# A change to a kernel

A Trainium2 kernel in raw Bass. Each change is traced through the code before it is run; then its result is given, and at the end why.

## The inputs

From the reference program:

~~~python
kernel_name = 'mk_xattn_ffn_d4_seqx_r8_31d0da'
~~~

The reference program's inputs, by name, type and shape:

~~~text
x: float32 [128, 64, 128]
ctx_768: float32 [128, 64, 96]
L0_xattn_Wq: float32 [128, 1024]
L0_xattn_Wk: float32 [96, 1024]
L0_xattn_Wv: float32 [96, 1024]
L0_xattn_Wo: float32 [1024, 128]
L0_xattn_bo: float32 [128]
L0_ffn_shared_w1: float32 [256, 128]
L0_ffn_shared_w2: float32 [128, 256]
L0_ffn_expert_w1: float32 [8, 256, 128]
L0_ffn_expert_w2: float32 [8, 128, 256]
L0_ffn_router_w: float32 [8, 128]
L0_ffn_ln_gamma: float32 [128]
L0_ffn_ln_beta: float32 [128]
L1_xattn_Wq: float32 [128, 128]
L1_xattn_bq: float32 [128]
L1_xattn_Wk: float32 [96, 128]
L1_xattn_bk: float32 [128]
L1_xattn_Wv: float32 [96, 128]
L1_xattn_bv: float32 [128]
L1_xattn_Wo: float32 [128, 128]
L1_xattn_bo: float32 [128]
L1_ffn_w1: float32 [128, 512]
L1_ffn_b1: float32 [512]
L1_ffn_w2: float32 [512, 128]
L1_ffn_b2: float32 [128]
L2_xattn_Wq: float32 [128, 1024]
L2_xattn_Wk: float32 [96, 1024]
L2_xattn_Wv: float32 [96, 1024]
L2_xattn_Wo: float32 [1024, 128]
L2_xattn_bo: float32 [128]
L2_ffn_m1: float32 [128, 64]
L2_ffn_m2: float32 [64, 8, 64]
L2_ffn_mb: float32 [8, 64]
L2_ffn_w1: float32 [128, 8, 64]
L2_ffn_w2: float32 [64, 8, 128]
L2_ffn_b2: float32 [128]
L3_xattn_w_q: float32 [128, 1024]
L3_xattn_w_k: float32 [96, 1024]
L3_xattn_w_v: float32 [96, 1024]
L3_xattn_w_out: float32 [1024, 128]
L3_xattn_b_out: float32 [128]
L3_ffn_gate_w: float32 [8, 128]
L3_ffn_experts_gate_up: float32 [8, 352, 128]
L3_ffn_experts_down: float32 [8, 128, 176]
L3_ffn_shared_gate_w: float32 [352, 128]
L3_ffn_shared_up_w: float32 [352, 128]
L3_ffn_shared_down_w: float32 [128, 352]
L3_ffn_shared_expert_gate_w: float32 [1, 128]
~~~

## The kernel

This version passes the check below. Parts that the changes do not touch are left out, as marked.

~~~python
from contextlib import ExitStack
import numpy as np
import concourse.bass as bass
from concourse import mybir
F32 = mybir.dt.float32
F32R = mybir.dt.float32r
ALU = mybir.AluOpType
ACT = mybir.ActivationFunctionType
AX = mybir.AxisListType
P = 128
D = 128
CTX = 96
SEQ = 64
NT = 64
G = 4
NG = NT // G
GT = G * P
EPS = 1e-5
class Core:
    def __init__(self, nc, ctx, dram):
        self.nc, self.dram = nc, dram
        def sb(name, shape, dt=F32):
            return ctx.enter_context(nc.sbuf_tensor(name, shape, dt))
# ... lines 24 to 27 left out
        self.xT = [sb(f"xT{s}", [P, GT]) for s in range(2)]
# ... lines 29 to 33 left out
        self.ident = sb("ident", [P, P])
# ... lines 35 to 37 left out
        self.bank = [ctx.enter_context(nc.psum_tensor(f"bank{i}", [P, 512], F32)) for i in range(8)]
# ... lines 39 to 44 left out
    def sb(name, shape, dt=F32):
        return stack.enter_context(nc.sbuf_tensor(name, shape, dt))
    def sem(name):
        taken.append(nc.alloc_semaphore(name))
        return taken[-1]
    return sb, sem
def normalise_group(nc, dve, c, j, xh_ready, xt_done):
    dve.wait_ge(xt_done, j)
    for t in range(G):
        last = nc.vector.tensor_scalar(c.xh[:, t, :], c.x[:, j * G + t, :], c.stats[:, j * G + t, 0:1],
                                       c.rstd[:, bass.ds(j * G + t, 1)], ALU.subtract, ALU.mult)
    last.then_inc(xh_ready, 1)
def transpose_group(nc, pe, c, bank, j, xh_ready, xt_done):
    pe.wait_ge(xh_ready, j + 1)
    for t in range(G):
        last = nc.tensor.transpose(bank[:, t * P:(t + 1) * P], c.xh[:, t, :], c.ident[:, :])
    last.then_inc(xt_done, 1)
def keep_transposed(nc, act, c, bank, j, slot, xt_done, xT_ready, affine=None):
    act.wait_ge(xt_done, j + 1)
    if affine is None:
        nc.scalar.activation(c.xT[slot][:, :], bank[:, :], ACT.Copy).then_inc(xT_ready, 1)
    else:
        nc.scalar.activation(c.xT[slot][:, :], bank[:, :], ACT.Identity, scale=affine[:, 0:1], bias=affine[:, 1:2])\
            .then_inc(xT_ready, 1)
# ... lines 69 to 80 left out
def sweep(engine, group):
    group(0, 0, True)
    with engine.Fori(0, NG // 2 - 1) as j:
        group(2 * j + 1, 1, False)
        group(2 * j + 2, 0, False)
    group(NG - 1, 1, False)
def take_stats(nc, dve, c, i, bn_done, stats_done):
    nc.vector.memset(c.spacer[:, :], 0.0)
    for t in range(G):
        last = nc.vector.bn_stats(c.bn[:, t, :], c.x[:, i * G + t, :])
# ... lines 91 to 94 left out
        last = nc.vector.bn_aggr(c.group_stats[:, t, :], c.bn[:, t, :])
    last.then_inc(stats_done, 1)
    dve.wait_ge(stats_done, i + 1)
    nc.vector.tensor_copy(c.stats[:, bass.ts(i, G), :], c.group_stats[:, :, :])
def load_stream(c):
    nc = c.nc
    with ExitStack() as st:
        _, sem = phase(nc, st)
        x_in = [sem(f"x_in{q}") for q in range(4)]
        ident_in, pad_set = sem("ident_in"), sem("pad_set")
        bn_done, stats_done = sem("ld_bn_done"), sem("ld_stats_done")
        with nc.Block() as block:
            @block.sync
            def _(sp):
# ... lines 109 to 111 left out
                sp.dma_start(c.ident[:, :], c.dram["ident"]).then_inc(ident_in, 16)
# ... lines 113 to 126 left out
def token_scales(c, tag, twice=False):
    nc = c.nc
    r = c.rstd[:, 0:NT]
    with ExitStack() as st:
        sb, sem = phase(nc, st)
        first = sb(f"first{tag}", [P, NT])
        sums_ready, root_ready, chain = sem(f"var_eps{tag}"), sem(f"root{tag}"), sem(f"chain{tag}")
        with nc.Block() as block:
# ... lines 135 to 140 left out
            def _(dve):
                count = [0]
                def link(ins):
                    count[0] += 1
                    ins.then_inc(chain, 1)
                    dve.wait_ge(chain, count[0])
                for n in range(1 + twice):
# ... lines 148 to 154 left out
                    dve.sem_inc(sums_ready, 1)
# ... lines 156 to 163 left out
class Softmax:
# ... lines 165 to 172 left out
        self.s_bank, self.pt_bank, self.o_bank = c.bank[2:4], c.bank[4], c.bank[7]
# ... lines 174 to 177 left out
    def start(self, pe):
        pe.sem_inc(self.S_done, 2)
        pe.sem_inc(self.O_done, 2)
        for free_at_first in (self.dA_kept, self.dB_kept, self.out_read):
            pe.sem_inc(free_at_first, 1)
# ... lines 183 to 198 left out
    def output(self, pe, i, k):
        n = i * self.KS + k
        pe.wait_ge(self.dA_kept, n + 2)
        pe.wait_ge(self.dB_kept, n + 2)
        if k == 0:
            pe.wait_ge(self.out_read, i + 1)
        for t in range(G):
            for h in range(2):
                last = self.c.nc.tensor.matmul(self.o_bank[:, t * D:(t + 1) * D], self.diag[:, k % 2, t, h, :],
                                               self.values[:, k % 2, t, h, :], start=(k == 0 and t == 0 and h == 0),
                                               stop=(k == self.KS - 1 and t == G - 1 and h == 1),
                                               skip_group_check=True)
        last.then_inc(self.O_done, 1)
    def keep_diag_first(self, act, i, k):
# ... lines 213 to 215 left out
        self.c.nc.scalar.activation(self.diag[0:SEQ, k % 2, :, :, 0:SEQ],
                                    self.pt_bank[0:SEQ, :].rearrange("p (t h q) -> p t h q", t=G, h=2),
                                    ACT.Copy).then_inc(self.dA_kept, 1)
# ... lines 219 to 233 left out
    def maxima(self, dve, i, k):
        dve.wait_ge(self.S_done, i * self.KS + k + 3)
        self.c.nc.vector.tensor_reduce(self.neg_max[:, k % 2, :],
                                       self.s_bank[k % 2][:, :].rearrange("p (b q) -> p b q", b=8),
                                       axis=AX.X, op=ALU.max, negate=True).then_inc(self.max_ready, 1)
# ... lines 239 to 247 left out
def load_context(sp, c, ct, ct_in, users_done, per_group, extra):
    for j in range(2):
        sp.dma_start(ct[j][0:CTX, :], c.dram["ctxT"][:, j * GT:(j + 1) * GT]).then_inc(ct_in[j], 16)
    with sp.Fori(1, NG // 2) as m:
        for slot in range(2):
            j = 2 * m + slot
            sp.wait_ge(users_done, (j - 1) * per_group + extra)
            sp.dma_start(ct[slot][0:CTX, :], c.dram["ctxT"][:, bass.ts(j, GT)]).then_inc(ct_in[slot], 16)
def split_context(nc, pool, c, ct, ct_hi, ct_lo, j, slot, turn, ct_in, ct_split):
    pool.wait_ge(ct_in[slot], 16 * (turn + 1))
# ... lines 258 to 262 left out
def wide_attention(c, tag, heads, dh, scale):
    nc, dram = c.nc, c.dram
    K, KS, RH = CTX, heads // 2, 4
    with ExitStack() as st:
        sb, sem0 = phase(nc, st)
        sem = lambda name: sem0(f"{name}_{tag}")
# ... lines 269 to 280 left out
        xh_ready, xt_done, xT_ready, xT_split = sem("xh_ready"), sem("xt_done"), sem("xT_ready"), sem("xT_split")
        T_done, V_done = sem("T_done"), sem("V_done")
        tA_kept, tB_kept, vA_kept, vB_kept = (sem(n) for n in ("tA_kept", "tB_kept", "vA_kept", "vB_kept"))
        x_done, bn_done, stats_done = (sem(n) for n in ("x_done", "bn_done", "stats_done"))
        rounds = heads // RH
        with nc.Block() as block:
# ... lines 287 to 302 left out
            def _(pe):
                m.start(pe)
                for free_at_first in (tA_kept, tB_kept, vA_kept, vB_kept):
                    pe.sem_inc(free_at_first, 1)
# ... lines 307 to 318 left out
                def output(i, k):
                    pe.wait_ge(vA_kept, i * KS + k + 2)
                    pe.wait_ge(vB_kept, i * KS + k + 2)
                    m.output(pe, i, k)
                def group(i, slot, first):
                    for k in range(KS):
                        n = i * KS + k
                        before = (i, k - 1) if k else (i - 1, KS - 1)
# ... lines 327 to 329 left out
                        if k == KS - 1:
                            pe.wait_ge(xT_ready, i + 2)
# ... lines 332 to 359 left out
            def _(act):
                for r in range(rounds):
                    act.wait_ge(folded, r + 1)
                    hs = slice(r * RH, (r + 1) * RH)
                    nc.scalar.activation(A_hi[:, hs, :], c.bank[2 * r][:, 0:RH * K].rearrange("p (h k) -> p h k", h=RH),
                                         ACT.Copy, scale=scale).then_inc(hi_kept, 1)
                    nc.scalar.activation(M_hi[:, hs, :], c.bank[2 * r + 1][0:K, :].rearrange("p (h d) -> p h d", h=RH),
                                         ACT.Copy).then_inc(hi_kept, 1)
                keep_transposed(nc, act, c, t_bank[0], 0, 0, xt_done, xT_ready)
                def group(i, slot, first):
                    for k in range(KS):
                        n = i * KS + k
                        act.wait_ge(T_done, 2 * n + 1)
                        act.wait_ge(m.S_done, n + 1)
                        nc.scalar.activation(tT[:, k % 2, 0, :], t_bank[0][0:K, :], ACT.Copy).then_inc(tA_kept, 1)
                        act.wait_ge(V_done, 2 * n + 1)
                        act.wait_ge(m.O_done, n + 1)
                        nc.scalar.activation(m.values[:, k % 2, 0:2, :, :].rearrange("p t h d -> p (t h d)"),
                                             v_bank[0][:, :], ACT.Copy).then_inc(vA_kept, 1)
                        if k or not first:
                            m.keep_diag_first(act, *((i, k - 1) if k else (i - 1, KS - 1)))
                        if k == KS - 2:
                            keep_transposed(nc, act, c, t_bank[0], i + 1, 1 - slot, xt_done, xT_ready)
                        m.exponentials(act, i, k)
# ... lines 384 to 386 left out
            def _(dve):
                normalise_group(nc, dve, c, 0, xh_ready, xt_done)
                for r in range(rounds):
                    hs = slice(r * RH, (r + 1) * RH)
                    dve.wait_ge(hi_kept, 2 * r + 1)
                    nc.vector.scalar_tensor_tensor(out=A_lo[:, hs, :].rearrange("p h k -> p (h k)"),
                                                   in0=c.bank[2 * r][:, 0:RH * K], scalar=scale,
                                                   in1=A_hi[:, hs, :].bitcast(F32).rearrange("p h k -> p (h k)"),
                                                   op0=ALU.mult, op1=ALU.subtract).then_inc(lo_kept, 1)
# ... lines 396 to 401 left out
                def add_output(i):
                    dve.wait_ge(m.O_done, (i + 1) * KS + 2)
                    xg = c.x[:, bass.ts(i, G), :]
                    nc.vector.tensor_tensor(xg, m.o_bank[:, :].rearrange("p (t d) -> p t d", t=G), xg, ALU.add)\
                        .then_inc(m.out_read, 1)
                def finish(i):
                    xg = c.x[:, bass.ts(i, G), :]
                    dve.wait_ge(m.out_read, i + 2)
                    nc.vector.tensor_tensor(xg, xg, bo[:, :].unsqueeze(1).to_broadcast([P, G, D]), ALU.add)\
                        .then_inc(x_done, 1)
                    dve.wait_ge(x_done, i + 1)
                    take_stats(nc, dve, c, i, bn_done, stats_done)
                def group(i, slot, first):
# ... lines 415 to 439 left out
def narrow_attention(c, tag, heads, dh, scale):
    nc, dram = c.nc, c.dram
    K, KS = CTX, heads // 2
    with ExitStack() as st:
        sb, sem0 = phase(nc, st)
        sem = lambda name: sem0(f"{name}_{tag}")
# ... lines 446 to 459 left out
        xt_bank, ot_bank, qv_bank, y_bank = c.bank[0], c.bank[1], c.bank[5], c.bank[6]
        w_in, ct_in, ct_split, w_split = sem("w_in"), [sem("ct_in0"), sem("ct_in1")], sem("ct_split"), sem("w_split")
        xh_ready, xt_done, xT_ready, xT_split = sem("xh_ready"), sem("xt_done"), sem("xT_ready"), sem("xT_split")
# ... lines 463 to 465 left out
        OT_done, oT_kept, Y_done, sum_done = (
            sem(n) for n in ("OT_done", "oT_kept", "Y_done", "sum_done"))
        x_done, bn_done, stats_done = (sem(n) for n in ("x_done", "bn_done", "stats_done"))
# ... lines 469 to 478 left out
        with nc.Block() as block:
# ... lines 480 to 485 left out
            def _(pool):
# ... lines 487 to 491 left out
                def group(i, slot, turn):
                    for k in range(KS):
# ... lines 494 to 497 left out
                        for h in range(2):
                            old, new = 2 * ((k - 2) % KS) + h, 2 * k + h
                            v_head = v[slot][:, :, new * dh:(new + 1) * dh]
                            nc.gpsimd.tensor_tensor(m.values[:, k % 2, :, h, new * dh:(new + 1) * dh], v_head, one,
                                                    ALU.mult).then_inc(values_ready, 1)
# ... lines 503 to 509 left out
            def _(pe):
                m.start(pe)
                pe.sem_inc(sum_done, 1)
# ... lines 513 to 531 left out
                def output(i, k):
                    pe.wait_ge(values_ready, 4 * (i * KS + k + 1))
                    m.output(pe, i, k)
# ... lines 535 to 539 left out
                def projection_out(i):
                    pe.wait_ge(oT_kept, i + 1)
                    pe.wait_ge(sum_done, i + 1)
# ... lines 543 to 545 left out
                    last.then_inc(Y_done, 1)
                def group(i, slot, turn):
                    first, more = is_first(i), turn is not None
# ... lines 549 to 576 left out
            def _(act):
                keep_transposed(nc, act, c, xt_bank, 0, 0, xt_done, xT_ready)
                act.wait_ge(w_in, 16 * len(loads))
                def keep_qk(j, slot):
# ... lines 581 to 583 left out
                    nc.scalar.activation(kT[slot][:, :], xt_bank[:, :], ACT.Identity, bias=bk[:, 0:1]).then_inc(k_kept, 1)
                def keep_out(i):
                    act.wait_ge(m.O_done, (i + 1) * KS + 2)
                    nc.scalar.activation(o[:, :], m.o_bank[:, :], ACT.Copy).then_inc(m.out_read, 1)
                def keep_transposed_out(i):
                    act.wait_ge(OT_done, i + 1)
                    nc.scalar.activation(oT[:, :], ot_bank[:, :], ACT.Copy).then_inc(oT_kept, 1)
                def group(i, slot, turn):
                    first, more = is_first(i), turn is not None
                    for k in range(KS):
                        m.exponentials(act, i, k)
                        if k or not first:
                            m.keep_diag_first(act, *((i, k - 1) if k else (i - 1, KS - 1)))
                        if k == 1 and not first:
                            keep_out(i - 1)
                        if k == 2 and not first:
                            keep_transposed_out(i - 1)
                        if k == 3 and more:
                            keep_transposed(nc, act, c, xt_bank, i + 1, 1 - slot, xt_done, xT_ready)
                        if k == 5 and more:
                            keep_qk(i + 1, 1 - slot)
# ... lines 605 to 610 left out
            def _(dve):
# ... lines 612 to 619 left out
                def keep_v(j, slot):
                    dve.wait_ge(V_done, j + 1)
                    nc.vector.tensor_tensor(v[slot][:, :, :], qv_bank[:, :].rearrange("p (t f) -> p t f", t=G),
                                            bv[:, :].unsqueeze(1).to_broadcast([P, G, P]), ALU.add).then_inc(v_kept, 1)
# ... lines 624 to 630 left out
                def add_output(i):
                    dve.wait_ge(Y_done, i + 1)
                    xg = c.x[:, bass.ts(i, G), :]
                    nc.vector.tensor_tensor(xg, y_bank[:, :].rearrange("p (t d) -> p t d", t=G), xg, ALU.add)\
                        .then_inc(sum_done, 1)
                def finish(i):
                    dve.wait_ge(sum_done, i + 2)
                    xg = c.x[:, bass.ts(i, G), :]
                    nc.vector.tensor_tensor(xg, xg, bo[:, :].unsqueeze(1).to_broadcast([P, G, D]), ALU.add)\
                        .then_inc(x_done, 1)
                    dve.wait_ge(x_done, i + 1)
                    take_stats(nc, dve, c, i, bn_done, stats_done)
                def group(i, slot, turn):
                    first, more = is_first(i), turn is not None
# ... lines 645 to 669 left out
class Chain:
    def __init__(self, engine, sem, i, per):
        self.engine, self.sem, self.base, self.per, self.n = engine, sem, i * per, per, 0
    def link(self, ins):
        self.n += 1
        ins.then_inc(self.sem, 1)
        self.engine.wait_ge(self.sem, self.base + self.n)
    def close(self):
        assert self.n == self.per, self.n
class Experts:
    def __init__(self, c, tag, E, F, gated, router_width, chain_length):
        self.c, self.tag, self.E, self.F, self.gated = c, tag, E, F, gated
        self.R, self.chain_length = router_width, chain_length
    def run(self, load_weights, prepare_dve, prepare_pool, prepare_pe, prepare_act, route, weights, affine, row_scale):
        c, tag, E, F, gated, R = self.c, self.tag, self.E, self.F, self.gated, self.R
# ... lines 685 to 689 left out
        sb, sem = self.sb, self.sem
        h = sb(f"h{tag}", [F, NH, GT])
        silu = sb(f"silu{tag}", [F, NB, GT]) if gated else None
        logits = sb(f"logits{tag}", [P, G, R])
# ... lines 694 to 696 left out
        xh_ready, xt_done, xT_ready, xT_split = sem("xh_ready"), sem("xt_done"), sem("xT_ready"), sem("xT_split")
        router_done, logits_kept, shifted_ready, e_ready = (
            sem(n) for n in ("router_done", "logits_kept", "shifted_ready", "e_ready"))
        H_done, silu_done, h_ready, Y_done, Y_read, added, x_done = (
            sem(n) for n in ("H_done", "silu_done", "h_ready", "Y_done", "Y_read", "added", "x_done"))
        part = sb(f"part{tag}", [P, 2, G, D])
        acc = sb(f"acc{tag}", [P, G, D])
        bn_done, stats_done, chain = sem("bn_done"), sem("stats_done"), sem("chain")
        W1_hi, W1_lo, U1_hi, U1_lo, W2, WR = weights
        xt_chunk = C // 2 + 2
        with nc.Block() as block:
# ... lines 708 to 711 left out
            def _(pool):
                prepare_pool(pool)
                pool.sem_inc(Y_read, NY)
                def group(i, slot, first):
                    for ex in range(1, E):
                        pool.wait_ge(Y_read, i * E + ex + 1 + NY)
                        if ex > 1:
                            pool.wait_ge(added, i * (E - 1) + ex - 1)
                        nc.gpsimd.tensor_tensor(acc[:, :, :], acc[:, :, :], part[:, ex % 2, :, :], ALU.add)\
                            .then_inc(added, 1)
                sweep(pool, group)
            @block.tensor
            def _(pe):
                pe.sem_inc(h_ready, NB)
                transpose_group(nc, pe, c, xr_bank, 0, xh_ready, xt_done)
                prepare_pe(pe)
                def output(i, ex):
                    pe.wait_ge(h_ready, i * C + 2 * ex + 2 + NB)
                    behind = 1 if E % 2 and ex == 0 else NY
                    pe.wait_ge(Y_read, i * E + ex - behind + 1 + NY)
                    for t in range(G):
                        for j in range(2):
                            last = nc.tensor.matmul(y_bank[ex % NY][:, t * D:(t + 1) * D],
                                                    h[:, (2 * ex + j) % NH, t * P:(t + 1) * P],
                                                    W2[:, 2 * ex + j, :], start=(t == 0 and j == 0),
                                                    stop=(t == G - 1 and j == 1), skip_group_check=True)
                    last.then_inc(Y_done, 1)
                def group(i, slot, first):
# ... lines 740 to 763 left out
            def _(act):
                prepare_act(act)
                keep_transposed(nc, act, c, xr_bank, 0, 0, xt_done, xT_ready, affine)
                def group(i, slot, first):
# ... lines 768 to 785 left out
            def _(dve):
# ... lines 787 to 789 left out
                def add(i, slot, ex):
                    dve.wait_ge(Y_done, i * E + ex + 1)
# ... lines 792 to 797 left out
                def finish(i, slot):
                    add(i, slot, E - 1)
                    dve.wait_ge(added, (i + 1) * (E - 1))
                    xg = c.x[:, bass.ts(i, G), :]
                    nc.vector.tensor_tensor(xg, acc[:, :, :], xg, ALU.add).then_inc(x_done, 1)
                    dve.wait_ge(x_done, i + 1)
                    take_stats(nc, dve, c, i, bn_done, stats_done)
                def group(i, slot, first):
                    ch = Chain(dve, chain, i, self.chain_length)
# ... lines 807 to 815 left out
                    for n in range(C):
# ... lines 817 to 822 left out
                        if gated:
                            dve.wait_ge(silu_done, i * C + n + 1)
                            nc.vector.tensor_tensor(h[:, n % NH, :], up_bank[n % NB][0:F, :], silu[:, n % NB, :],
                                                    ALU.mult).then_inc(h_ready, 1)
# ... lines 827 to 858 left out
def ternary_moe(c):
    nc, dram = c.nc, c.dram
    E = 9
    x = Experts(c, "M0", E, P, False, 8, 10)
    with ExitStack() as st:
        x.sb, sem0 = phase(nc, st)
        x.sem = sem = lambda name: sem0(f"{name}_M0")
        sb = x.sb
        x.gates, x.top = sb("gatesM0", [P, 2, G, E]), sb("topM0", [P, G])
        order = sb("order8M0", [P, 8])
        probs, eq = sb("probsM0", [P, G, 8]), sb("eqM0", [P, G, 8])
        total, largest, key_max = sb("totalM0", [P, G]), sb("largestM0", [P, G]), sb("key_maxM0", [P, G])
# ... lines 871 to 877 left out
        def load_weights(sp):
# ... lines 879 to 882 left out
            sp.dma_start(order[:, :], dram["first8"]).then_inc(wr_in, 16)
        def prepare_dve(dve):
            count = [0]
            def link(ins):
                count[0] += 1
                ins.then_inc(rounded, 1)
                dve.wait_ge(rounded, count[0])
            for m, rows in ((0, 2 * E), (1, E)):
# ... lines 891 to 911 left out
                nc.vector.tensor_tensor(Q, Q, W, ALU.add).then_inc(quant_ready, 1)
            dve.wait_ge(wr_in, 48)
            nc.vector.memset(x.gates[:, :, :, :], 1.0)
        def prepare_pe(pe):
            for m in range(2):
                pe.wait_ge(quant_ready, m + 1)
                for n in range(2 * E):
# ... lines 919 to 921 left out
                    nc.tensor.transpose(c.bank[k % 2][:, 0:P], quant[:, n, :], c.ident[:, :]).then_inc(w_transposed, 1)
            pe.wait_ge(wr_in, 48)
            pe.wait_ge(w_kept, 4 * E)
        def prepare_act(act):
            for m, W in ((0, W1), (1, W2)):
                for n in range(2 * E):
                    k = m * 2 * E + n
                    act.wait_ge(w_transposed, k + 1)
                    nc.scalar.activation(W[:, n, :], c.bank[k % 2][:, 0:P], ACT.Copy).then_inc(w_kept, 1)
# ... lines 931 to 938 left out
def gated_moe(c):
    nc, dram = c.nc, c.dram
    E, F = 10, 88
    x = Experts(c, "M3", E, F, True, 9, 20)
    with ExitStack() as st:
        x.sb, sem0 = phase(nc, st)
        x.sem = sem = lambda name: sem0(f"{name}_M3")
        sb = x.sb
        x.gates, x.top = sb("gatesM3", [P, 2, G, E]), sb("topM3", [P, G])
        order = sb("order8M3", [P, 8])
        probs, eq = sb("probsM3", [P, G, 8]), sb("eqM3", [P, G, 8])
        sigmoid = sb("sigmoid", [P, G])
        rest, eq2 = sb("restM3", [P, G, 8]), sb("eq2M3", [P, G, 8])
        total, largest, key_max = sb("totalM3", [P, G]), sb("largestM3", [P, G]), sb("key_maxM3", [P, G])
# ... lines 953 to 988 left out
def piecewise_ffn(c):
    nc, dram = c.nc, c.dram
    N, LAG = 4, 3
    with ExitStack() as st:
        sb, sem0 = phase(nc, st)
        sem = lambda name: sem0(f"{name}_P1")
        w1, b1, w2, b2 = sb("pw1", [P, N * P]), sb("pb1", [P, N]), sb("pw2", [P, N, D]), sb("pb2", [P, D])
        shift = sb("pshift", [P, 3])
        hb, u, X, rest = (sb(n, [P, 2, GT]) for n in ("phb", "pu", "pX", "prest"))
        G0, G1, part, h = (sb(n, [P, N, GT]) for n in ("pG0", "pG1", "ppart", "ph"))
        y = sb("py", [P, G, D])
        h_bank, o_bank, xt_bank = c.bank[0:2], c.bank[4:6], c.bank[6]
        w_in, shift_set = sem("w_in"), sem("shift_set")
        xh_ready, xt_done, xT_ready = sem("xh_ready"), sem("xt_done"), sem("xT_ready")
# ... lines 1003 to 1007 left out
        chain, bn_done, stats_done = sem("chain"), sem("bn_done"), sem("stats_done")
        def before(i, n, lag):
            return (i, n - lag) if n >= lag else (i - 1, N + n - lag)
        with nc.Block() as block:
            @block.sync
            def _(sp):
                for dst, name in ((w1[:, :], "L1w1"), (b1[:, :], "L1b1"), (w2[:, :, :], "L1w2"), (b2[:, :], "L1b2")):
                    sp.dma_start(dst, dram[name]).then_inc(w_in, 16)
            @block.gpsimd
            def _(pool):
# ... lines 1018 to 1020 left out
                with pool.Fori(0, NG) as i:
                    for n in range(N):
# ... lines 1023 to 1028 left out
                        nc.gpsimd.tensor_tensor(G1[:, n, :], G1[:, n, :], part[:, n, :], ALU.mult)\
                            .then_inc(product_ready, 1)
            @block.tensor
            def _(pe):
                for two_free in (hb_ready, u_ready, part_ready, out_read):
                    pe.sem_inc(two_free, 2)
                pe.sem_inc(sum_ready, N)
                pe.sem_inc(O_done, N)
                transpose_group(nc, pe, c, xt_bank, 0, xh_ready, xt_done)
                pe.wait_ge(w_in, 64)
                def hidden(i, n, slot):
                    if n == 0:
                        pe.wait_ge(xT_ready, i + 1)
                    pe.wait_ge(hb_ready, i * N + n + 1)
                    nc.tensor.matmul(h_bank[n % 2][:, :], w1[:, n * P:(n + 1) * P], c.xT[slot][:, :],
                                     start=True, stop=True).then_inc(H_done, 1)
                def output(i, n, slot):
                    pe.wait_ge(h_ready, i * N + n + 1)
                    if n == 0:
                        pe.wait_ge(out_read, i + 1)
                    for t in range(G):
                        last = nc.tensor.matmul(o_bank[slot][:, t * D:(t + 1) * D], h[:, n, t * P:(t + 1) * P],
                                                w2[:, n, :], start=(t == 0 and n == 0),
                                                stop=(t == G - 1 and n == N - 1), skip_group_check=True)
                    last.then_inc(O_done, 1)
                def group(i, slot, first):
                    for n in range(N):
                        if n < N - 2:
                            hidden(i, n + 2, slot)
                        else:
                            hidden(i + 1, n + 2 - N, 1 - slot)
                        if n == 1:
                            transpose_group(nc, pe, c, xt_bank, i + 1, xh_ready, xt_done)
                        if n >= LAG or not first:
                            output(*before(i, n, LAG), slot if n >= LAG else 1 - slot)
                hidden(0, 0, 0)
                hidden(0, 1, 0)
                sweep(pe, group)
                for n in range(N - LAG, N):
                    output(NG - 1, n, 1)
            @block.scalar
            def _(act):
                keep_transposed(nc, act, c, xt_bank, 0, 0, xt_done, xT_ready)
# ... lines 1072 to 1078 left out
                def look_up(i, n):
# ... lines 1080 to 1082 left out
                    nc.scalar.activation(G0[:, n, :], X[:, n % 2, :], ACT.Gelu, bias=shift[:, 0:1])
                    nc.scalar.activation(G1[:, n, :], X[:, n % 2, :], ACT.Gelu, bias=shift[:, 1:2]).then_inc(knots, 1)
# ... lines 1085 to 1087 left out
                def group(i, slot, first):
                    for n in range(N):
                        if n < N - 1:
                            add_bias(i, n + 1)
                        else:
                            add_bias(i + 1, 0)
                        if n == 1:
                            keep_transposed(nc, act, c, xt_bank, i + 1, 1 - slot, xt_done, xT_ready)
                        if n or not first:
                            look_up(*before(i, n, 1))
                add_bias(0, 0)
                sweep(act, group)
                look_up(NG - 1, N - 1)
            @block.vector
            def _(dve):
                normalise_group(nc, dve, c, 0, xh_ready, xt_done)
                dve.wait_ge(w_in, 64)
                def rounded_sum(i, n):
                    dve.wait_ge(hb_ready, i * N + n + 3)
                    nc.vector.tensor_scalar(u[:, n % 2, :], hb[:, n % 2, :], GRID, None, ALU.add).then_inc(u_ready, 1)
                def knot(i, n):
                    dve.wait_ge(u_ready, i * N + n + 3)
                    dve.wait_ge(part_ready, i * N + n + 1)
                    nc.vector.tensor_scalar(X[:, n % 2, :], u[:, n % 2, :], -GRID - 0.125 + 1.0 / 512, QUARTER,
                                            ALU.add, ALU.add).then_inc(X_ready, 1)
                def distance(i, n):
                    dve.wait_ge(X_ready, i * N + n + 1)
                    nc.vector.scalar_tensor_tensor(out=rest[:, n % 2, :], in0=X[:, n % 2, :], scalar=QUARTER,
                                                   in1=u[:, n % 2, :], op0=ALU.subtract, op1=ALU.subtract)\
                        .then_inc(rest_ready, 1)
                def interpolated(i, n):
                    dve.wait_ge(product_ready, i * N + n + 1)
                    dve.wait_ge(O_done, i * N + n + 1)
                    nc.vector.tensor_tensor(h[:, n, :], G1[:, n, :], G0[:, n, :], ALU.add).then_inc(sum_ready, 1)
                def rounded(i, n):
                    dve.wait_ge(sum_ready, i * N + n + N + 1)
                    nc.vector.tensor_scalar(h[:, n, :], h[:, n, :], GRID, GRID, ALU.add, ALU.subtract)\
                        .then_inc(h_ready, 1)
                def add_output(i, slot):
                    ch = Chain(dve, chain, i, 2)
                    dve.wait_ge(O_done, (i + 1) * N + N)
                    nc.vector.tensor_tensor(y[:, :, :], o_bank[slot][:, :].rearrange("p (t d) -> p t d", t=G),
                                            b2[:, :].unsqueeze(1).to_broadcast([P, G, D]), ALU.add).then_inc(out_read, 1)
                    dve.wait_ge(out_read, i + 3)
                    ch.link(nc.vector.tensor_scalar(y[:, :, :], y[:, :, :], GRID, GRID, ALU.add, ALU.subtract))
                    xg = c.x[:, bass.ts(i, G), :]
                    ch.link(nc.vector.tensor_tensor(xg, y[:, :, :], xg, ALU.add))
                    ch.close()
                def group(i, slot, first):
                    for n in range(N):
                        older = n >= LAG or not first
                        rounded_sum(i, n)
                        if older:
                            interpolated(*before(i, n, LAG))
                        knot(i, n)
                        if older:
                            rounded(*before(i, n, LAG))
                        distance(i, n)
                        if n == 0:
                            normalise_group(nc, dve, c, i + 1, xh_ready, xt_done)
                        if n == N - 1 and not first:
                            add_output(i - 1, 1 - slot)
                            take_stats(nc, dve, c, i - 1, bn_done, stats_done)
                sweep(dve, group)
                for n in range(N - LAG, N):
                    interpolated(NG - 1, n)
                    rounded(NG - 1, n)
                add_output(NG - 1, 1)
# ... lines 1156 to 1183 stand in the diff
                for dst, name in loads:
# ... lines 1185 to 1283 stand in the diff
        _, sem = phase(nc, st)
        stored = sem("stored")
        with nc.Block() as block:
            @block.sync
            def _(sp):
                for q in range(4):
                    s = slice(q * NT // 4, (q + 1) * NT // 4)
                    sp.dma_start(c.dram["out"][:, s, :], c.x[:, s, :]).then_inc(stored, 16)
                sp.wait_ge(stored, 64)
ATTENTIONS = {
    "L0": dict(heads=8, dh=128, scale=128.0 ** -0.5),
    "L1": dict(heads=16, dh=8, scale=8.0 ** -0.5),
    "L2": dict(heads=16, dh=64, scale=64.0 ** -0.5),
    "L3": dict(heads=16, dh=64, scale=64.0 ** -0.5),
}
FFNS = {"L0": ternary_moe, "L1": piecewise_ffn, "L2": masked_ffn, "L3": gated_moe}
def build(nc, dram, only=None):
    with ExitStack() as ctx:
        c = Core(nc, ctx, dram)
        load_stream(c)
        for layer in ATTENTIONS:
            if only in (None, f"a{layer}"):
                token_scales(c, f"a{layer}")
                (narrow_attention if layer == "L1" else wide_attention)(c, layer, **ATTENTIONS[layer])
            if only in (None, f"f{layer}"):
                token_scales(c, f"f{layer}", twice=(layer == "L0"))
                FFNS[layer](c)
        store_stream(c)
def lay_out(inp):
    a = {k: np.asarray(v) for k, v in inp.items()}
    o = {
        "x": a["x"].reshape(NT, P, D).transpose(1, 0, 2),
        "ctxT": a["ctx_768"].reshape(NT * P, CTX).T,
        "ident": np.eye(P, dtype=np.float32),
    }
    names = {"L0": "Wq Wk Wv Wo bo", "L1": "Wq Wk Wv Wo bo", "L2": "Wq Wk Wv Wo bo", "L3": "w_q w_k w_v w_out b_out"}
    for layer, cfg in ATTENTIONS.items():
        wq, wk, wv, wo, bo = (a[f"{layer}_xattn_{n}"] for n in names[layer].split())
        h, dh = cfg["heads"], cfg["dh"]
# ... lines 1323 to 1333 left out
    w1 = np.concatenate([a["L0_ffn_shared_w1"][None], a["L0_ffn_expert_w1"]])
    w2 = np.concatenate([a["L0_ffn_shared_w2"][None], a["L0_ffn_expert_w2"]])
    o["L0w1"] = w1.reshape(18, P, D).transpose(1, 0, 2)
    o["L0w2"] = w2.transpose(1, 0, 2).reshape(D, 18, P)
# ... lines 1338 to 1368 left out
~~~

## The check

Each version is built for the chip and then run in the instruction-level simulator with its race detector on. The run must end, and the outputs must be finite and agree with the reference within bounds. A version can fail by a data race, a semaphore race, a deadlock, NaN or inf, wrong values, a read of memory that it has not written, or a refusal by the build. The simulator fills memory that was never written with NaN and refuses most reads of bytes that still belong to an earlier tile.

## Change 1, to the kernel above

~~~diff
--- before.py
+++ after.py
@@ -1156,28 +1156,31 @@
                 take_stats(nc, dve, c, NG - 1, bn_done, stats_done)
 def masked_ffn(c):
     nc, dram = c.nc, c.dram
+    DL, F, PARTS = 64, 512, 8
     with ExitStack() as st:
         sb, sem0 = phase(nc, st)
         sem = lambda name: sem0(f"{name}_K2")
-        m1, m2, w1, w2, b2 = (sb("m1", [P, 64]), sb("m2", [65, 512]), sb("kw1", [P, 512]), sb("kw2", [P, 4, D]),
+        m1, m2, w1, w2, b2 = (sb("m1", [P, DL]), sb("m2", [DL + 1, F]), sb("kw1", [P, F]), sb("kw2", [P, G, D]),
                               sb("kb2", [P, D]))
-        order = sb("order64", [P, 64])
-        lr = sb("lr", [65, GT])
-        eq = sb("eq", [P, 2, 8, 64])
-        largest, key_max = sb("klargest", [P, 2, 8]), sb("kkey_max", [P, 2, 8])
-        chosen = sb("chosen", [P, 2, 512])
-        chosenT = sb("chosenT", [P, 2, 512])
+        order = sb("order64", [P, F // PARTS])
+        lr = [sb(f"lr{s}", [DL + 1, GT]) for s in range(2)]
+        eq = sb("eq", [P, 2, PARTS, F // PARTS])
+        largest, key_max = sb("klargest", [P, 2, PARTS]), sb("kkey_max", [P, 2, PARTS])
+        chosen, chosenT = sb("chosen", [P, 2, F]), sb("chosenT", [P, 2, F])
         lr_bank, mask_bank, mid_bank, cT_bank, o_bank, xt_bank = (c.bank[0], c.bank[1:3], c.bank[3:5], c.bank[5],
                                                                   c.bank[6], c.bank[7])
         w_in, ones_set = sem("w_in"), sem("ones_set")
         xh_ready, xt_done, xT_ready = sem("xh_ready"), sem("xt_done"), sem("xT_ready")
         lr_done, lr_ready = sem("lr_done"), sem("lr_ready")
-        M_done, largest_ready, eq_ready, key_ready, chosen_ready, cT_done, cT_ready, Y_done = (
-            sem(n) for n in ("M_done", "largest_ready", "eq_ready", "key_ready", "chosen_ready", "cT_done", "cT_ready",
-                             "Y_done"))
-        chain, sum_done, bn_done, stats_done = sem("chain"), sem("sum_done"), sem("bn_done"), sem("stats_done")
+        mask_done, mid_done, largest_ready, eq_ready, key_ready, key_max_ready, picked, chosen_ready = (
+            sem(n) for n in ("mask_done", "mid_done", "largest_ready", "eq_ready", "key_ready", "key_max_ready", "picked",
+                             "chosen_ready"))
+        cT_done, cT_ready, Y_done = sem("cT_done"), sem("cT_ready"), sem("Y_done")
+        x_done, sum_done, bn_done, stats_done = sem("x_done"), sem("sum_done"), sem("bn_done"), sem("stats_done")
         loads = ((m1[:, :], "L2m1"), (m2[:, :], "L2m2"), (w1[:, :], "L2w1"), (w2[:, :, :], "L2w2"), (b2[:, :], "L2b2"),
                  (order[:, :], "first64"))
+        def before(i, t, lag):
+            return (i, t - lag) if t >= lag else (i - 1, G + t - lag)
         with nc.Block() as block:
             @block.sync
             def _(sp):
@@ -1185,99 +1188,157 @@
                     sp.dma_start(dst, dram[name]).then_inc(w_in, 16)
             @block.gpsimd
             def _(pool):
-                nc.gpsimd.memset(lr[64:65, :], 1.0).then_inc(ones_set, 1)
+                for s in range(2):
+                    nc.gpsimd.memset(lr[s][DL:DL + 1, :], 1.0).then_inc(ones_set, 1)
                 pool.wait_ge(w_in, 16 * len(loads))
                 with pool.Fori(0, NG) as i:
                     for t in range(G):
-                        pool.wait_ge(eq_ready, i * G + t + 1)
+                        pool.wait_ge(eq_ready, i * G + t + 3)
                         nc.gpsimd.tensor_tensor(eq[:, t % 2, :, :], eq[:, t % 2, :, :],
-                                                order[:, :].unsqueeze(1).to_broadcast([P, 8, 64]), ALU.mult)\
+                                                order[:, :].unsqueeze(1).to_broadcast([P, PARTS, F // PARTS]), ALU.mult)\
                             .then_inc(key_ready, 1)
             @block.tensor
             def _(pe):
-                pe.sem_inc(chosen_ready, 2)
+                for two_free in (eq_ready, chosen_ready, cT_done):
+                    pe.sem_inc(two_free, 2)
                 pe.sem_inc(cT_ready, 1)
                 pe.sem_inc(sum_done, 1)
                 transpose_group(nc, pe, c, xt_bank, 0, xh_ready, xt_done)
                 pe.wait_ge(w_in, 16 * len(loads))
-                pe.wait_ge(ones_set, 1)
-                with pe.Fori(0, NG) as i:
+                pe.wait_ge(ones_set, 2)
+                def low_rank(i, slot):
                     pe.wait_ge(xT_ready, i + 1)
-                    nc.tensor.matmul(lr_bank[0:64, :], m1[:, :], c.xT[0][:, :], start=True, stop=True).then_inc(lr_done, 1)
-                    pe.wait_ge(lr_ready, i + 1)
-                    def output(t):
-                        n = i * G + t
-                        pe.wait_ge(chosen_ready, n + 3)
-                        pe.wait_ge(cT_ready, n + 1)
-                        for f in range(4):
-                            last = nc.tensor.transpose(cT_bank[:, f * P:(f + 1) * P], chosen[:, t % 2, f * P:(f + 1) * P],
-                                                       c.ident[:, :])
-                        last.then_inc(cT_done, 1)
-                        pe.wait_ge(cT_ready, n + 2)
+                    nc.tensor.matmul(lr_bank[0:DL, :], m1[:, :], c.xT[slot][:, :], start=True, stop=True)\
+                        .then_inc(lr_done, 1)
+                def products(i, t, slot):
+                    n = i * G + t
+                    if t == 0:
+                        pe.wait_ge(lr_ready, i + 1)
+                    pe.wait_ge(eq_ready, n + 1)
+                    nc.tensor.matmul(mask_bank[t % 2][:, :], lr[slot][:, t * P:(t + 1) * P], m2[:, :],
+                                     start=True, stop=True).then_inc(mask_done, 1)
+                    pe.wait_ge(chosen_ready, n + 1)
+                    nc.tensor.matmul(mid_bank[t % 2][:, :], c.xT[slot][:, t * P:(t + 1) * P], w1[:, :],
+                                     start=True, stop=True).then_inc(mid_done, 1)
+                def turn(i, t):
+                    n = i * G + t
+                    pe.wait_ge(chosen_ready, n + 3)
+                    pe.wait_ge(cT_ready, n + 1)
+                    for f in range(4):
+                        last = nc.tensor.transpose(cT_bank[:, f * P:(f + 1) * P], chosen[:, t % 2, f * P:(f + 1) * P],
+                                                   c.ident[:, :])
+                    last.then_inc(cT_done, 1)
+                def output(i, t):
+                    pe.wait_ge(cT_ready, i * G + t + 2)
+                    if t == 0:
+                        pe.wait_ge(sum_done, i + 1)
+                    for f in range(4):
+                        last = nc.tensor.matmul(o_bank[:, t * D:(t + 1) * D], chosenT[:, t % 2, f * P:(f + 1) * P],
+                                                w2[:, f, :], start=(t == 0 and f == 0), stop=(t == G - 1 and f == 3),
+                                                skip_group_check=True)
+                    last.then_inc(Y_done, 1)
+                def group(i, slot, first):
+                    for t in range(G):
+                        if t < G - 1:
+                            products(i, t + 1, slot)
+                        else:
+                            products(i + 1, 0, 1 - slot)
+                        if t >= 2 or not first:
+                            output(*before(i, t, 2))
+                        if t >= 1 or not first:
+                            turn(*before(i, t, 1))
                         if t == 0:
-                            pe.wait_ge(sum_done, i + 1)
-                        for f in range(4):
-                            last = nc.tensor.matmul(o_bank[:, t * D:(t + 1) * D], chosenT[:, t % 2, f * P:(f + 1) * P],
-                                                    w2[:, f, :], start=(t == 0 and f == 0), stop=(t == G - 1 and f == 3),
-                                                    skip_group_check=True)
-                        if t == G - 1:
-                            last.then_inc(Y_done, 1)
-                    for t in range(G):
-                        n = i * G + t
-                        pe.wait_ge(chosen_ready, n + 1)
-                        nc.tensor.matmul(mask_bank[t % 2][:, :], lr[:, t * P:(t + 1) * P], m2[:, :], start=True, stop=True)
-                        nc.tensor.matmul(mid_bank[t % 2][:, :], c.xT[0][:, t * P:(t + 1) * P], w1[:, :], start=True,
-                                         stop=True).then_inc(M_done, 1)
-                        if t:
-                            output(t - 1)
-                    transpose_group(nc, pe, c, xt_bank, i + 1, xh_ready, xt_done)
-                    output(G - 1)
+                            transpose_group(nc, pe, c, xt_bank, i + 1, xh_ready, xt_done)
+                        if t == 1:
+                            low_rank(i + 1, 1 - slot)
+                low_rank(0, 0)
+                products(0, 0, 0)
+                sweep(pe, group)
+                output(NG - 1, G - 2)
+                turn(NG - 1, G - 1)
+                output(NG - 1, G - 1)
             @block.scalar
             def _(act):
+                def keep_low_rank(i, slot):
+                    act.wait_ge(lr_done, i + 1)
+                    nc.scalar.activation(lr[slot][0:DL, :], lr_bank[0:DL, :], ACT.Copy).then_inc(lr_ready, 1)
+                def keep_turned(i, t):
+                    act.wait_ge(cT_done, i * G + t + 3)
+                    nc.scalar.activation(chosenT[:, t % 2, :], cT_bank[:, :], ACT.Copy).then_inc(cT_ready, 1)
+                def group(i, slot, first):
+                    for t in range(G):
+                        if t >= 1 or not first:
+                            keep_turned(*before(i, t, 1))
+                        if t == 0:
+                            keep_transposed(nc, act, c, xt_bank, i + 1, 1 - slot, xt_done, xT_ready)
+                        if t == 1:
+                            keep_low_rank(i + 1, 1 - slot)
                 keep_transposed(nc, act, c, xt_bank, 0, 0, xt_done, xT_ready)
-                with act.Fori(0, NG) as i:
-                    act.wait_ge(lr_done, i + 1)
-                    nc.scalar.activation(lr[0:64, :], lr_bank[0:64, :], ACT.Copy).then_inc(lr_ready, 1)
-                    def keep(t):
-                        act.wait_ge(cT_done, i * G + t + 1)
-                        nc.scalar.activation(chosenT[:, t % 2, :], cT_bank[:, :], ACT.Copy).then_inc(cT_ready, 1)
-                    for t in range(G - 1):
-                        keep(t)
-                    keep_transposed(nc, act, c, xt_bank, i + 1, 0, xt_done, xT_ready)
-                    keep(G - 1)
+                keep_low_rank(0, 0)
+                sweep(act, group)
+                keep_turned(NG - 1, G - 1)
             @block.vector
             def _(dve):
                 normalise_group(nc, dve, c, 0, xh_ready, xt_done)
                 dve.wait_ge(w_in, 16 * len(loads))
-                with dve.Fori(0, NG) as i:
-                    ch = Chain(dve, chain, i, 2 * G + 1)
-                    for t in range(G):
-                        n, s = i * G + t, t % 2
-                        dve.wait_ge(M_done, n + 1)
-                        logits = mask_bank[s][:, :].rearrange("p (j y) -> p j y", j=8)
-                        nc.vector.reduce_max(largest[:, s, :], logits, AX.X).then_inc(largest_ready, 1)
-                        dve.wait_ge(largest_ready, n + 1)
-                        nc.vector.tensor_tensor(eq[:, s, :, :], logits,
-                                                largest[:, s, :].unsqueeze(2).to_broadcast([P, 8, 64]), ALU.is_equal)\
-                            .then_inc(eq_ready, 1)
-                        dve.wait_ge(key_ready, n + 1)
-                        ch.link(nc.vector.reduce_max(key_max[:, s, :], eq[:, s, :, :], AX.X))
-                        ch.link(nc.vector.tensor_tensor(eq[:, s, :, :], eq[:, s, :, :],
-                                                        key_max[:, s, :].unsqueeze(2).to_broadcast([P, 8, 64]),
-                                                        ALU.is_equal))
-                        nc.vector.scalar_tensor_tensor(out=chosen[:, s, :], in0=mid_bank[s][:, :], scalar=0.0,
-                                                       in1=eq[:, s, :, :].rearrange("p j y -> p (j y)"), op0=ALU.max,
-                                                       op1=ALU.mult).then_inc(chosen_ready, 1)
-                        if t == 0:
-                            normalise_group(nc, dve, c, i + 1, xh_ready, xt_done)
-                    dve.wait_ge(Y_done, i + 1)
+                def per_part(a):
+                    return a.unsqueeze(2).to_broadcast([P, PARTS, F // PARTS])
+                def logits(t):
+                    return mask_bank[t % 2][:, :].rearrange("p (j y) -> p j y", j=PARTS)
+                def find_largest(i, t):
+                    dve.wait_ge(mask_done, i * G + t + 1)
+                    nc.vector.reduce_max(largest[:, t % 2, :], logits(t), AX.X).then_inc(largest_ready, 1)
+                def mark_largest(i, t):
+                    dve.wait_ge(largest_ready, i * G + t + 1)
+                    nc.vector.tensor_tensor(eq[:, t % 2, :, :], logits(t), per_part(largest[:, t % 2, :]), ALU.is_equal)\
+                        .then_inc(eq_ready, 1)
+                def find_key(i, t):
+                    dve.wait_ge(key_ready, i * G + t + 1)
+                    nc.vector.reduce_max(key_max[:, t % 2, :], eq[:, t % 2, :, :], AX.X).then_inc(key_max_ready, 1)
+                def mark_key(i, t):
+                    dve.wait_ge(key_max_ready, i * G + t + 1)
+                    nc.vector.tensor_tensor(eq[:, t % 2, :, :], eq[:, t % 2, :, :], per_part(key_max[:, t % 2, :]),
+                                            ALU.is_equal).then_inc(picked, 1)
+                def choose(i, t):
+                    dve.wait_ge(cT_done, i * G + t + 1)
+                    dve.wait_ge(mid_done, i * G + t + 1)
+                    dve.wait_ge(picked, i * G + t + 1)
+                    nc.vector.scalar_tensor_tensor(out=chosen[:, t % 2, :], in0=mid_bank[t % 2][:, :], scalar=0.0,
+                                                   in1=eq[:, t % 2, :, :].rearrange("p j y -> p (j y)"), op0=ALU.max,
+                                                   op1=ALU.mult).then_inc(chosen_ready, 1)
+                def add_output(i):
+                    dve.wait_ge(Y_done, (i + 1) * G)
                     xg = c.x[:, bass.ts(i, G), :]
                     nc.vector.tensor_tensor(xg, o_bank[:, :].rearrange("p (t d) -> p t d", t=G), xg, ALU.add)\
                         .then_inc(sum_done, 1)
+                def finish(i):
                     dve.wait_ge(sum_done, i + 2)
-                    ch.link(nc.vector.tensor_tensor(xg, xg, b2[:, :].unsqueeze(1).to_broadcast([P, G, D]), ALU.add))
-                    ch.close()
+                    xg = c.x[:, bass.ts(i, G), :]
+                    nc.vector.tensor_tensor(xg, xg, b2[:, :].unsqueeze(1).to_broadcast([P, G, D]), ALU.add)\
+                        .then_inc(x_done, 1)
+                    dve.wait_ge(x_done, i + 1)
                     take_stats(nc, dve, c, i, bn_done, stats_done)
+                def group(i, slot, first):
+                    for t in range(G):
+                        find_largest(i, t)
+                        if t >= 1 or not first:
+                            find_key(*before(i, t, 1))
+                        mark_largest(i, t)
+                        if t >= 1 or not first:
+                            mark_key(*before(i, t, 1))
+                            choose(*before(i, t, 1))
+                        if t == 0:
+                            normalise_group(nc, dve, c, i + 1, xh_ready, xt_done)
+                        if t == 2 and not first:
+                            add_output(i - 1)
+                        if t == 3 and not first:
+                            finish(i - 1)
+                sweep(dve, group)
+                find_key(NG - 1, G - 1)
+                mark_key(NG - 1, G - 1)
+                choose(NG - 1, G - 1)
+                add_output(NG - 1)
+                finish(NG - 1)
 def store_stream(c):
     nc = c.nc
     with ExitStack() as st:
~~~

### Trace

1. The diff, hunk by hunk.
 - Names and sizes: DL=64, F=512, PARTS=8. `lr` becomes two buffers. `M_done` splits into `mask_done` and `mid_done`, `key_max_ready`, `picked` and `x_done` are new, and `chain` goes. `before` is added.
 - Pool: two memsets of row 64. The `eq_ready` wait becomes n+3.
 - PE: seeds of 2 on `eq_ready`, `chosen_ready`, `cT_done`, and 1 on `cT_ready`, `sum_done`. Software-pipelined `low_rank`, `products`, `turn`, `output` run under `sweep`, with a tail.
 - ACT: `keep_low_rank`, `keep_turned`, `keep_transposed` with alternating slots.
 - DVE: six stages, with `add_output` and `finish` one group late.

2. Space, shapes and names. `lr` grows by 512 × 4 = 2 KiB per partition; the other shapes have the same values (512/8 = 64, G = 4 for `kw2`). Banks are unchanged: 0 lr, 1-2 mask, 3-4 mid, 5 cT, 6 o, 7 xt. Row 64 of both `lr` buffers is written by Pool, and `pe.wait_ge(ones_set, 2)` needs both. Rows 0-63 come from `keep_low_rank`. Pool touches SBUF only, and each DVE instruction has at most one PSUM tensor input.

3. Mask banks. With n = i*G+t, `mark_largest(n)` brings `eq_ready` to n+3. `products(n)` waits for n+1, which is `mark_largest(n-2)`, the last reader of bank n%2. For n=0 and 1 the seed 2 suffices; n=2 needs 3, from n=0; n=63 needs 64, from n=61. Is `find_largest(n-2)` also done? `mark_largest` waits on its `largest_ready`, so yes. Pool waits n+3, the exact marker.

4. Could a seed and a real increment be confused? DVE's first increment of `eq_ready` or `chosen_ready` follows `mask_done`, whose matmul PE issues after the seeds. `cT_ready` and `sum_done` are likewise downstream of PE work. `cT_done` is incremented by PE alone. No wait can be met by a substitute.

5. The `eq` slot. Pool's product n follows marker n; `find_key(n)` waits `key_ready` n+1; `mark_key(n)` waits `key_max_ready` n+1; `choose(n)` waits `picked` n+1. Can `mark_largest(n)` overwrite `eq` while `choose(n-2)` still reads it? DVE order is choose(n-2), find_largest(n), find_key(n-1), mark_largest(n), and the wait on `largest_ready` n+1 requires a later instruction of the same strict-FIFO queue to be complete. The slot is free. Pool's item n-1 is in the other slot.

6. Mid banks and `chosen`. `products(n)` waits `chosen_ready` n+1, which is `choose(n-2)`, the reader of that mid bank. `choose(n)` waits `cT_done` n+1; `turn(m)` gives m+3, so this is `turn(n-2)`, the reader of `chosen[n%2]`. `mid_done` n+1 covers the product read.

7. `cT_bank` and `chosenT`. `turn(n)` waits `cT_ready` n+1, meaning `keep_turned(n-1)`; n=0 uses the seed. `output(n)` waits n+2. What holds `keep_turned(n)` off `chosenT[n%2]` while `output(n-2)` reads it? ACT waits `cT_done` n+3. In `group`, `output` of lag 2 precedes `turn` of lag 1, so even `output(n-1)` precedes `turn(n)`. The Trainium skill's TensorE page states that matmuls complete in program order, so `turn(n)` complete implies `output(n-2)` complete.

8. `xT` and bank 7. `keep_transposed(i+1)` fills slot (i+1)%2 after `xt_done` i+2. PE put transpose i+1 in group i at t=0, after `products(i-1,3)` issued in group i-1 at t=2, the last user of that slot. Bank 7: PE waited `xT_ready` i+1 in `low_rank(i)` before transpose i+1; for i=0 that is `low_rank(0, 0)`. New xT is read after `low_rank(i+1)` has waited on it.

9. `lr` and bank 0. `keep_low_rank(i+1)` waits `lr_done` i+2, issued at group i, t=1, after the last mask product of i-1. `low_rank(i+1)` overwrites bank 0 after `products(i,0)` waited `lr_ready` i+1 in the previous group's t=3, or in the prologue. Both are closed.

10. Output bank. `output(i,0)` waits `sum_done` i+1: seed plus `add_output(0..i-1)`. `add_output(i)` waits `Y_done` 4(i+1), now incremented once per tile. Only t=0, f=0 has start, which by the Trainium skill's PSUM page clears the whole bank's written bits; the later column blocks overwrite first and then add. No other group opens in bank 6 meanwhile.

11. Deadlock, middle group i. PE t=0: products(4i+1) needs choose(4i-1), which is at DVE t=0 and needs mask 4i from the group before. Then output(4i-2), turn(4i-1), transpose i+1 needing normalise i+1 at DVE t=0, itself needing only `xt_done` i+1. PE t=1: products(4i+2) needs choose(4i), DVE t=1; output(4i-1) needs ACT's t=0 copy; then turn(4i) and low_rank. PE t=2: products(4i+3) needs choose(4i+1), DVE t=2, which needs turn(4i-1). Does output(4i), waiting on `add_output(i-1)` at DVE t=2, close a cycle? That add needs `Y_done` 4i, reached by output(4i-1) at PE t=1. It does not. PE t=3: products(4i+4) needs choose(4i+2), which needs mask 4i+3 (t=2) and turn(4i) (t=1). It also needs `lr_ready` i+2, from ACT t=1 after turn(4i) and low_rank. No edge points forward.

12. First group. Outputs 0 and 1 and turns 0 to 2 are issued; ACT and DVE skip lagged items by the same `first` tests. choose(0) needs `cT_done` 1, met by the seed 2. turn(0) needs `chosen_ready` 3 and `cT_ready` 1.

13. Last group, i=15, then tail. PE has output to 61 and turn to 62; the tail issues output 62, turn 63, output 63, giving `Y_done` 64. ACT's tail copies 63. DVE's tail chooses 63, adds and finishes 15; `add_output(14)` and `finish(14)` ran in the group. Pool covers 64 tiles. The extra products(64) need `eq_ready` 65 and `chosen_ready` 65, from n=62, both present. Their input is the padding group 16; the pad-setting lines are left out, but the piecewise phase prints hidden products on that same group, and nobody reads products(64).

14. The removed chain. The key maximum and the mark have their own waits, and the bias add's wait is `x_done` i+1 in `finish`, before `take_stats`. `add_output` to the bias add waits `sum_done` i+2. Updating x and stats of group i-1 touches other columns than normalise i+1, and normalise i-1 lies two groups back.

15. Weighing: every new sharing has a counted wait or an in-order queue behind it. The riskiest access is `keep_turned(n)` overwriting `chosenT[n%2]`, closed by `act.wait_ge(cT_done, i * G + t + 3)` with output before turn on PE. The forecast is that the check is passed.

Verdict before the run: it passes the check (chance of passing: 92 in 100).

### Result

The version passed the check.

## Why change 1 passed

A near version failed with a data race:

~~~text
RaceCondition: Single-core race (core 0)
WRITE(chosen) without proper synchronization with prior op READ(chosen) which is PE instruction #15940, but this WRITE is only synchronized with PE instructions through #15935.
Prior Instruction I-13050 :  PE Matmult wait:S[cT_ready_K2]>=62 out=[dt.float32@bank5_set:[[512, 128], [1, 128]]] in=[dt.float32@ident_set:[[128, 128], [1, 128]], dt.float32@chosen_set+512:[[1024, 128], [1, 128]]] start_tensor_calc=True stop_tensor_calc=True is_transpose=True tile_size=(128, 128) tile_position=(0, 0) 
[cut]
~~~

From that version to this one:

~~~diff
--- before.py
+++ after.py
@@ -1200,6 +1200,6 @@
             @block.tensor
             def _(pe):
-                pe.sem_inc(eq_ready, 2)
-                pe.sem_inc(chosen_ready, 2)
+                for two_free in (eq_ready, chosen_ready, cT_done):
+                    pe.sem_inc(two_free, 2)
                 pe.sem_inc(cT_ready, 1)
                 pe.sem_inc(sum_done, 1)
@@ -1264,5 +1264,5 @@
                     nc.scalar.activation(lr[slot][0:DL, :], lr_bank[0:DL, :], ACT.Copy).then_inc(lr_ready, 1)
                 def keep_turned(i, t):
-                    act.wait_ge(cT_done, i * G + t + 1)
+                    act.wait_ge(cT_done, i * G + t + 3)
                     nc.scalar.activation(chosenT[:, t % 2, :], cT_bank[:, :], ACT.Copy).then_inc(cT_ready, 1)
                 def group(i, slot, first):
@@ -1301,4 +1301,5 @@
                                             ALU.is_equal).then_inc(picked, 1)
                 def choose(i, t):
+                    dve.wait_ge(cT_done, i * G + t + 1)
                     dve.wait_ge(mid_done, i * G + t + 1)
                     dve.wait_ge(picked, i * G + t + 1)
~~~

The place that could most easily have broken is the reuse of `chosen[:, t % 2, :]`. With n = i*G+t, `choose(n)` overwrites the slot that `turn(n-2)` reads. At n = 63 what orders the pair is `dve.wait_ge(cT_done, i * G + t + 1)`: with the seed of 2, n+1 requires n-1 turns, the last of them `turn(n-2)`.

The near version lacks that wait. Its message names a WRITE of `chosen` against a transpose into `bank5` that waits for `cT_ready_K2` >= 62 and reads `chosen_set+512`. Since `turn(n)` waits for n+1, this is `turn(61)`, slot 1. The write is likely `choose(63)`; the cut message does not print it. It is synchronized only through PE #15935, while the read is #15940.

The seed lets the first two chooses pass. The added 2 in `keep_turned` keeps that wait on the real turn n. The rule that a slot's reader must be known to be complete before its next writer comes from the code and the message.

On a chip. No chip run of this version is shown, and a pass in the simulator leaves that open.

The trace in hindsight. The forecast was right. Step 6 decided it: "`turn(m)` gives m+3, so this is `turn(n-2)`", the exact pair of the near version's message. Step 1 miscounts in "six stages": five tile stages are printed (`find_largest`, `mark_largest`, `find_key`, `mark_key`, `choose`), plus `add_output` and `finish`. The other counts hold on recount, among them `chosen_ready` 65 from n=62 and `Y_done` 64. Step 13 rests partly on left-out padding lines; the pass settles for the simulator that the extra products on group 16 do no harm there. Step 15 ranks `chosenT` as riskiest, whereas the near version broke at `chosen`, which step 6 had closed.

To carry over. When a kernel is pipelined so that the matmul for item n is issued before the transpose that reads item n-2, check that this transpose is known to be complete before the next writer of the two-slot buffer, for example by a wait on that transpose's own count or on that of a later matmul or transpose, and that every wait on a newly seeded semaphore is shifted by the seed.
